# A change to a kernel

A Trainium2 kernel in raw Bass. Each change is traced through the code before it is run; then its result is given, and at the end why.

## The inputs

From the reference program:

~~~python
kernel_name = 'mk_seq_postln_d2_jaxref_r8_b3e881'
~~~

The reference program's inputs, by name, type and shape:

~~~text
L0_attn_x: float32 [16, 256, 128]
L0_attn_time_maa_x: float32 [1, 1, 128]
L0_attn_time_maa_w: float32 [1, 1, 128]
L0_attn_time_maa_k: float32 [1, 1, 128]
L0_attn_time_maa_v: float32 [1, 1, 128]
L0_attn_time_maa_r: float32 [1, 1, 128]
L0_attn_time_maa_g: float32 [1, 1, 128]
L0_attn_time_maa_w1: float32 [128, 160]
L0_attn_time_maa_w2: float32 [5, 32, 128]
L0_attn_time_decay: float32 [1, 1, 128]
L0_attn_time_decay_w1: float32 [128, 64]
L0_attn_time_decay_w2: float32 [64, 128]
L0_attn_W_r: float32 [128, 128]
L0_attn_W_k: float32 [128, 128]
L0_attn_W_v: float32 [128, 128]
L0_attn_W_g: float32 [128, 128]
L0_attn_W_o: float32 [128, 128]
L0_attn_ln_w: float32 [128]
L0_attn_ln_b: float32 [128]
L0_ffn_gate_w: float32 [8, 128]
L0_ffn_w1: float32 [8, 128, 512]
L0_ffn_b1: float32 [8, 512]
L0_ffn_w2: float32 [8, 512, 128]
L0_ffn_b2: float32 [8, 128]
L1_attn_Wq: float32 [128, 128]
L1_attn_Wk: float32 [128, 128]
L1_attn_Wv: float32 [128, 128]
L1_attn_cwq: float32 [128, 4]
L1_attn_cwk: float32 [128, 4]
L1_attn_cwv: float32 [128, 4]
L1_attn_Wb: float32 [128, 4]
L1_attn_Wid: float32 [128, 128]
L1_attn_alpha_id: float32 [4]
L1_attn_firs: float32 [4, 32, 3]
L1_attn_firl: float32 [4, 32, 63]
L1_attn_gW1: float32 [144, 128]
L1_attn_gb1: float32 [128]
L1_attn_gW2: float32 [128, 4]
L1_attn_gb2: float32 [4]
L1_attn_log_temp: float32 [4, 4]
L1_attn_floor_param: float32 [4, 4]
L1_attn_conv_res_logit: float32 [4]
L1_attn_o_norm_w: float32 [32]
L1_attn_Wo: float32 [128, 128]
L1_ffn_gate_w: float32 [128, 8]
L1_ffn_gate_b: float32 [8]
L1_ffn_w1: float32 [8, 128, 512]
L1_ffn_b1: float32 [8, 512]
L1_ffn_w2: float32 [8, 512, 128]
L1_ffn_b2: float32 [8, 128]
~~~

## The kernel

This version passes the check below. Parts that the changes do not touch are left out, as marked.

~~~python
from contextlib import ExitStack
import numpy as np
import concourse.bass as bass
from concourse import mybir
F32 = mybir.dt.float32
U32 = mybir.dt.uint32
I32 = mybir.dt.int32
ALU = mybir.AluOpType
ACT = mybir.ActivationFunctionType
AX_X = mybir.AxisListType.X
P = 128
SEQ = 256
# ... lines 13 to 15 left out
GTOK = GT * P
GSEQ = GTOK // SEQ
NG = TOK // GTOK
LN_EPS = 1e-5
NE, FC = 8, 4
REGION = TOK + P
DUMMY = NE * REGION // P
ROW = P + 2
# ... lines 24 to 30 left out
        self.sem, self.n = sem, 0
# ... lines 32 to 73 left out
def tile_table(v, then, run, C, cnt, over, base, skipped, le, lt, ef, ends, NT, route, s_ends):
# ... lines 75 to 79 left out
    v.tensor_copy(base[0][:, 4:], cnt[:])
    then(v.tensor_scalar(skipped[:], cnt[:], -1.0, float(REGION // P), ALU.mult, ALU.add))
    for q in range(3):
        a, b, d = base[q % 2], base[1 - q % 2], 1 << q
        then(v.tensor_tensor(b[:, 4:], a[:, 4:], a[:, 4 - d:4 + NE - d], ALU.add))
    j_of = C["tiles"][0:1, 0:NT]
    then(v.tensor_tensor(le[:], base[1][:, 4:].unsqueeze(1).broadcast_to([1, NT, NE]),
                         j_of.unsqueeze(2).broadcast_to([1, NT, NE]), ALU.is_le))
    v.tensor_reduce(ef[:, 0], le[:], AX_X, ALU.add)
    then(v.tensor_tensor(lt[:], le[:], skipped[:].unsqueeze(1).broadcast_to([1, NT, NE]), ALU.mult))
    then(v.tensor_reduce(ef[:, 1], lt[:], AX_X, ALU.add))
    then(v.tensor_tensor(ef[:, 1], ef[:, 1], j_of, ALU.add))
    then(v.tensor_scalar(ef[:, 0], ef[:, 0], float(NE - 1), None, ALU.min))
    then(v.tensor_scalar(ef[:, 1], ef[:, 1], float(DUMMY), None, ALU.min))
    v.tensor_copy(route["expert"][:], ef[:, 0])
    return v.tensor_copy(route["tile"][:], ef[:, 1])
def end_pads(eng, s_ends, ends, pad, regions, experts, s_pads):
    eng.wait_ge(s_ends, 1)
    for e in experts:
        end = eng.value_load(ends[0:1, e:e + 1], min_val=0, max_val=e * REGION + TOK)
        eng.dma_start(regions[bass.ds(end, P), :], pad[:]).then_inc(s_pads, 16)
def lion_stage(nc, sem, x_in, x_out, w, consts, route):
    where, columns = constant_columns("diag", "ident")
    D_MIX, D_DECAY, NF = 32, 64, 5
    PE8 = P + NE
    x_rows = x_in.rearrange("(g t p) c -> g p t c", t=GT, p=P)
    o_rows = x_out.rearrange("(g t p) c -> g p t c", t=GT, p=P)
    xT_rows = w["xT"].rearrange("p (g s t) -> g p s t", s=GSEQ, t=SEQ)
    v_dram = nc.dram_tensor("lion_values", (2 * GTOK, P), F32, kind="Internal").ap()
    v_rows = v_dram.rearrange("(b t p) c -> b p t c", b=2, p=P)
    v_chunks = v_dram.rearrange("(b m j) c -> b j m c", b=2, j=32)
    ctx = ExitStack()
    with ctx:
        def sb(name, shape, dt=F32):
            return ctx.enter_context(nc.sbuf_tensor("a_" + name, shape, dt))
        def bank(name, shape=(P, GTOK)):
            return ctx.enter_context(nc.psum_tensor("a_" + name, list(shape), F32))
# ... lines 117 to 123 stand in the diff
        decay = sb("decay", [P, 1])
        wT = sb("wT", [P, 5, P])
        lnwb = sb("lnwb", [P, 2])
        eps = sb("eps", [P, 2])
        xr = [sb(f"xr{i}", [P, GT, P]) for i in range(2)]
        xp = [sb(f"xp{i}", [P, GSEQ, SEQ + 2]) for i in range(2)]
        dx = sb("dx", [P, GTOK])
        nb = sb("nb", [P, GTOK])
        uf = sb("uf", [P, GTOK])
        ysb = sb("ysb", [P, GTOK])
        Ec = sb("Ec", [P, GSEQ, SEQ + 1])
        power = sb("power", [P, 1])
        vr = sb("vr", [P, GT])
# ... lines 137 to 143 stand in the diff
        ex = sb("ex", [P, 2, 2, GTOK])
        rk = [sb(f"rk{i}", [P, 4, GTOK]) for i in range(2)]
        kx = sb("kx", [P, 2, GTOK // 32, 4, 32])
        vx = [sb(f"vx{i}", [P, GTOK // 32, P]) for i in range(2)]
        vt = sb("vt", [P, GT, P])
        kt = sb("kt", [P, GT, P])
        st = [sb(f"st{i}", [P, GT, P]) for i in range(2)]
        at = [sb(f"at{i}", [P, 4, 2, P]) for i in range(2)]
        earlier = sb("earlier", [P, 32], U32)
        sq = sb("sq", [P, GTOK])
        sd = sb("sd", [P, GTOK])
        rs = sb("rs", [P, GTOK])
        gs = [sb(f"gs{i}", [P, GTOK]) for i in range(2)]
        th = sb("th", [P, GTOK])
        wv = sb("wv", [P, P])
        ya = sb("ya", [P, GTOK])
        yn = sb("yn", [P, GTOK])
        z = sb("z", [P, GT, P])
        bst = sb("bst", [P, GT, 6])
        mv = sb("mv", [P, GT, 2])
        rsv = sb("rsv", [P, GT])
        xo = [[sb(f"xo{i}{k}", [P, GT, ROW]) for k in range(2)] for i in range(2)]
        gw = sb("gw", [P, NE])
        won = sb("won", [P, P])
        woe = sb("woe", [P, P + NE])
        gsum = sb("gsum", [P, NE])
        xg = [sb(f"xg{i}", [P, GT, NE]) for i in range(2)]
        rl = sb("rl", [P, GT, NE])
        lg = sb("lg", [P, GT, NE])
        top = sb("top", [P, GT, 8])
        tex = sb("tex", [P, GT, 8])
        idx = sb("idx", [P, GT, 8], U32)
        idf = sb("idf", [P, 2, GT])
        pick = sb("pick", [P, 2, GT, NE])
        c0 = sb("c0", [P, 2 + GT, NE])
        c1 = sb("c1", [P, 2 + GT, NE])
        c2 = sb("c2", [P, 1 + GT, NE])
        run = sb("run", [P, NE])
        tok = sb("tok", [P, 2 * GT])
        pl = sb("pl", [P, GT, NE])
        mine = sb("mine", [P, 2, GT, NE])
        pf = sb("pf", [P, 2, GT])
        seat = [sb(f"seat{i}", [P, 2, GT], U32) for i in range(2)]
        se = sb("se", [P, GT])
        pad = sb("pad", [P, ROW])
        cnt = sb("cnt", [1, NE])
        over = sb("over", [1, NE, TOK // P])
        base = [sb(f"base{i}", [1, 4 + NE]) for i in range(2)]
        skipped = sb("skipped", [1, NE])
        le = sb("le", [1, NT_TOP2, NE])
        lt = sb("lt", [1, NT_TOP2, NE])
        ef = sb("ef", [1, 2, NT_TOP2])
        ends = sb("ends", [1, NE], I32)
# ... lines 197 to 203 stand in the diff
        s_h, s_ht, s_mm = sem("lion_mix_hidden"), sem("lion_mix_tanh"), sem("lion_mix_factors")
        s_xf, s_hd, s_hdt = sem("lion_factor_inputs"), sem("lion_decay_hidden"), sem("lion_decay_tanh")
        s_wd, s_ew = sem("lion_decay_logits"), sem("lion_decay_exp")
        s_nf, s_ex = sem("lion_running_sums"), sem("lion_decay_factors")
        s_rk, s_g, s_gs = sem("lion_r_k_projected"), sem("lion_gate_projected"), sem("lion_gate_silu")
        s_v, s_vt = sem("lion_v_projected"), sem("lion_v_rows")
        s_vd, s_vxp = [[sem(f"lion_v_{n}_{i}") for i in range(2)] for n in ("stored", "spread")]
        s_vz = sem("lion_v_zeros_set")
        s_kk, s_kd, s_ktp, s_kt = sem("lion_keys_scaled"), sem("lion_r_scaled"), sem("lion_keys_transposed"), sem("lion_key_rows")
        s_kx = [sem(f"lion_keys_spread_{i}") for i in range(2)]
        s_stp, s_st = sem("lion_states"), sem("lion_states_masked")
        s_sc, s_ata, s_atd = sem("lion_scores"), sem("lion_scores_copied"), sem("lion_diagonals_masked")
        s_y, s_sq = sem("lion_y"), sem("lion_y_squared")
        s_wvp, s_wv, s_ln = sem("lion_wv_product"), sem("lion_wv_copied"), sem("lion_norm_weights_halved")
        s_th = sem("lion_gate_tanh")
        s_var, s_sd, s_yn = sem("lion_y_variance"), sem("lion_y_deviation"), sem("lion_y_gated")
        s_o, s_z, s_lsd, s_xo = sem("lion_projected"), sem("lion_sum_stats"), sem("lion_sum_deviation"), sem("lion_rows_ready")
        s_out, s_lnv = [sem(f"lion_rows_out_{i}") for i in range(2)], sem("lion_y_logarithm")
        s_wg, s_wgc, s_xgp = sem("lion_gate_products"), sem("lion_gate_products_copied"), sem("lion_first_gate_sums")
        s_rl, s_top, s_tex, s_pick = sem("lion_gate_logits"), sem("lion_top_shifted"), sem("lion_top_exps"), sem("lion_picks")
        s_cnt, s_slot, s_scat, s_xb = sem("lion_counts"), sem("lion_slots"), [sem(f"lion_rows_scattered_{i}") for i in range(2)], sem("lion_second_rows")
        s_padr, s_ends, s_pads, s_mw = sem("lion_pad_row"), sem("lion_region_ends"), sem("lion_pads_out"), sem("lion_expert_weights_in")
        s_dve, s_pool = sem("lion_vector_steps"), sem("lion_pool_steps")
        by_group = lambda a: a.rearrange("p (j g) -> p g j", g=4)
        block = ctx.enter_context(nc.Block())
        @block.sync
        def _(sp):
            one = lambda rows, n: rows[n]
# ... lines 232 to 238 stand in the diff
                sp.dma_start(dst, src).then_inc(s_w, 16)
            for f in range(NF):
                r = D_MIX * f if f < 4 else D_DECAY
                sp.dma_start(maa_w2[r:r + D_MIX, f // 4, :], w["maa_w2"][f]).then_inc(s_w, 16)
            load_x(1)
            for b in range(2):
                sp.dma_start(xr[b][:], x_rows[b]).then_inc(s_xr[b], 16)
            sp.wait_ge(s_padr, 1)
            sp.dma_start(route["regions"][DUMMY * P:DUMMY * P + P], pad[:]).then_inc(s_pads, 16)
            def spread_values(n):
                b = n % 2
                sp.wait_ge(s_vt, n + 1)
                sp.dma_start(v_rows[b], vt[:]).then_inc(s_vd[b], 16)
                if n >= 2:
                    sp.wait_ge(s_y, n - 1)
                sp.wait_ge(s_vd[b], 16 * (n // 2) + 16)
                for h in range(4):
                    own = slice(32 * h, 32 * h + 32)
                    sp.dma_start(vx[b][own, :, own], v_chunks[b][:, :, own]).then_inc(s_vxp[b], 16)
            def store_rows(n):
                sp.wait_ge(s_xo, n + 1)
                sp.dma_start(o_rows[n], xo[n % 2][0][:, :, 0:P]).then_inc(s_out[n % 2], 16)
            sp.wait_ge(s_vz, 2)
            spread_values(0)
            for n in range(NG):
                if n + 1 < NG:
                    spread_values(n + 1)
                if n == 0:
                    sp.wait_ge(s_xf, NF)
                    sp.wait_ge(s_xgp, 1)
                    load_x(2)
                if n and n + 1 < NG:
                    sp.wait_ge(s_z, n)
                    sp.dma_start(xr[(n + 1) % 2][:], x_rows[n + 1]).then_inc(s_xr[(n + 1) % 2], 16)
                if n + 3 < NG:
                    sp.wait_ge(s_sc, 8 * n + 7)
                    load_x(n + 3)
                if n:
                    store_rows(n - 1)
                if n == NG - 3:
                    for dst, src in route["weights"]:
                        sp.dma_start(dst, src).then_inc(s_mw, 16)
            store_rows(NG - 1)
            end_pads(sp, s_ends, ends, pad, route["regions"], range(0, NE // 2), s_pads)
            for b in range(2):
# ... lines 284 to 290 stand in the diff
            mm = nc.tensor.matmul
            def keep_busy(out, a, k):
                for _ in range(k):
                    mm(out[:, 0:a.shape[1]], a[:, 0:P], a, start=True, stop=True, skip_group_check=True)
# ... lines 295 to 300 stand in the diff
            def first_factors(k):
                pe.wait_ge(s_ht, k + 1)
                for f, bank_f in enumerate((X0, X1)):
                    rows = slice(D_MIX * f, D_MIX * f + D_MIX)
                    mm(bank_f, maa_w2[rows, 0, :], hid1[rows, :], start=True, stop=True).then_inc(s_mm, 1)
            def next_factors(k):
                if k >= 2:
                    pe.wait_ge(s_lnv, k - 1)
                mm(X2, maa_w2[2 * D_MIX:3 * D_MIX, 0, :], hid1[2 * D_MIX:3 * D_MIX, :], start=True, stop=True).then_inc(s_mm, 1)
                pe.wait_ge(s_xf, NF * k + 1)
                mm(X0, maa_w2[3 * D_MIX:P, 0, :], hid1[3 * D_MIX:P, :], start=True, stop=True).then_inc(s_mm, 1)
# ... lines 312 to 324 stand in the diff
                i.then_inc(s_v, 1)
            def gate(k):
                if k >= 2:
                    pe.wait_ge(s_z, k - 1)
                mm(X2, wT[:, 3, :], xf[4][:], start=True, stop=True).then_inc(s_g, 1)
            def keys(k):
                pe.wait_ge(s_xf, NF * k + 5)
                mm(X1, wT[:, 1, :], xf[1][:], start=True, stop=True)
                pe.wait_ge(s_vt, k + 1)
                mm(X0, wT[:, 0, :], xf[3][:], start=True, stop=True).then_inc(s_rk, 1)
            def turn_keys(k):
                pe.wait_ge(s_kk, k + 1)
                for t in range(GT):
                    i = nc.tensor.transpose(X1[:, t * P:(t + 1) * P],
                                            rk[k % 2][:, 1 + 2 * (t % 2), t * P:(t + 1) * P], C["ident"])
                i.then_inc(s_ktp, 1)
            def states(k):
                pe.wait_ge(s_kt, k + 1)
                pe.wait_ge(s_gs, k + 1)
                for t in range(GT):
                    i = mm(X2[:, t * P:(t + 1) * P], kt[:, t ^ 1, :], vt[:, t ^ 1, :], start=True, stop=True)
                i.then_inc(s_stp, 1)
            def variance(n):
                pe.wait_ge(s_sq, n + 1)
                if n + 1 < NG:
                    pe.wait_ge(s_st, n + 2)
                mm(X2, C["mean8"], sq[:], start=True, stop=True).then_inc(s_var, 1)
            def project_out(n):
                pe.wait_ge(s_yn, n + 1)
                if n + 2 < NG:
                    pe.wait_ge(s_ew, n + 3)
                for t in range(GT - 1):
                    i = mm(X2[:, t * PE8:(t + 1) * PE8], yn[:, t * P:(t + 1) * P], woe[:], start=True, stop=True)
                i.then_inc(s_o, 1)
            def project_last():
                return mm(S4[:, GT - 1, 320:320 + PE8], yn[:, (GT - 1) * P:GTOK], woe[:], start=True, stop=True,
# ... lines 361 to 366 left out
            def count(out):
                mm(out[:, 0:GT * NE], C["before"], c0[:, 2:].rearrange("p t e -> p (t e)"),
                   start=True, stop=False, skip_group_check=True)
                return mm(out, C["ones"], c2[:].rearrange("p t e -> p (t e)"), start=False, stop=True, skip_group_check=True)
# ... lines 371 to 412 left out
            def step(n):
                more = n + 1 < NG
                for m in range(2 * GT):
# ... lines 416 to 451 left out
                    if m == 7 and not more:
                        pe.wait_ge(s_pick, n)
                        count(X1[:, 0:NE * (GT + 1)]).then_inc(s_cnt, 1)
                    if not more:
                        keep_busy(X0, con[:, 0:GTOK], 1)
# ... lines 457 to 461 left out
            pe.wait_ge(s_x[0], 16)
            x_logits(lambda t: S4[:, 2, NE * t:NE * t + NE], 0).then_inc(s_xgp, 1)
            first_factors(0)
            pe.wait_ge(s_wgc, 1)
            mm(S4[:, 1, 0:NE], won[:], gw[:], start=True, stop=True, skip_group_check=True)
            mm(S4[:, 1, NE:2 * NE], C["ones"], gw[:], start=True, stop=True,
               skip_group_check=True).then_inc(s_wg, 1)
            next_factors(0)
            decay_hidden(0)
            pe.wait_ge(s_wv, 2)
            pe.wait_ge(s_wgc, 2)
            logits_and_values(0)
            keys(0)
            gate(0)
            turn_keys(0)
            for n in range(NG):
                step(n)
            attend(NG - 1, 2 * GT - 1)
            keep_busy(X0, con[:, 0:GTOK], 1)
            variance(NG - 1)
            keep_busy(X0, con[:, 0:GTOK], 2)
            project_out(NG - 1)
            project_last().then_inc(s_rl, 1)
            pe.wait_ge(s_pick, NG)
            count(X1[:, 0:NE * (GT + 1)]).then_inc(s_cnt, 1)
        @block.gpsimd
        def _(pool):
            own = Steps(s_pool)
            def then(ins):
                pool.wait_ge(s_pool, own.mark(ins))
            for b in range(2):
                nc.gpsimd.memset(xp[b][:, :, 0:1], 0.0).then_inc(s_zero, 1)
                nc.gpsimd.memset(xp[b][:, :, SEQ + 1:SEQ + 2], 0.0).then_inc(s_zero, 1)
            nc.gpsimd.memset(eps[:], 64e-5).then_inc(s_zero, 1)
            nc.gpsimd.memset(power[:], -0.5).then_inc(s_zero, 1)
# ... lines 497 to 503 stand in the diff
                pool.wait_ge(s_slot, n + 1)
                for k in picks:
                    for t in range(GT):
                        nc.gpsimd.indirect_dma_start(route["regions"], bass.IndirectOffsetOnAxis(ap=seat[b][:, k, t:t + 1], axis=0),
                                                     xo[b][k][:, t, :], None).then_inc(s_scat[b], 16)
            def norm(n):
                b = n % 2
                pool.wait_ge(s_z, n + 1)
                then(nc.gpsimd.tensor_scalar(vr[:], mv[:, :, 1], LN_EPS, None, ALU.add))
                if n:
                    pool.wait_ge(s_pick, n)
                nc.gpsimd.tensor_tensor(rsv[:], vr[:], power[:].broadcast_to([P, GT]), ALU.pow).then_inc(s_lsd, 1)
                pool.wait_ge(s_lsd, n + 1)
                if n >= 2:
                    pool.wait_ge(s_out[b], 16 * (n // 2))
                    pool.wait_ge(s_scat[b], 32 * GT * (n // 2))
                for t in range(GT):
                    i = nc.gpsimd.tensor_scalar(xo[b][0][:, t, 0:P], z[:, t, :], mv[:, t, 0:1], rsv[:, t:t + 1],
                                                ALU.subtract, ALU.mult)
                i.then_inc(s_xo, 1)
                pool.wait_ge(s_xo, n + 1)
                nc.gpsimd.tensor_copy(xo[b][1][:, :, 0:P], xo[b][0][:, :, 0:P]).then_inc(s_xb, 1)
                pool.wait_ge(s_xb, n + 1)
            for b in range(2):
                nc.gpsimd.memset(vx[b][:], 0.0).then_inc(s_vz, 1)
            for n in range(NG - 1):
                if n:
                    norm(n - 1)
                if n >= 2:
                    scatter(n - 2)
                if n:
                    nc.gpsimd.drain()
            scatter(NG - 3, (0,))
            norm(NG - 2)
            scatter(NG - 3, (1,))
            nc.gpsimd.drain()
            scatter(NG - 2)
            norm(NG - 1)
            nc.gpsimd.drain()
            scatter(NG - 1)
            for b in range(2):
                pool.wait_ge(s_scat[b], 64 * NG)
        @block.scalar
        def _(act):
            act.wait_ge(s_w, NW)
            act.wait_ge(s_zero, NZ)
            op = nc.scalar.activation
            def spread(n, half):
                for h in range(4):
                    i = op(kx[:, 1, 8 * half:8 * half + 8, h, :],
                           rk[n % 2][:, 3, half * 256:half * 256 + 256].rearrange("p (c j) -> p c j", j=32),
                           ACT.Copy, scale=C["heads4"][:, h:h + 1])
                i.then_inc(s_kx[half], 1)
            def mix_hidden(k):
                act.wait_ge(s_h, k + 1)
# ... lines 559 to 565 stand in the diff
                    act.wait_ge(s_vd[(k - 1) % 2], 16 * ((k - 1) // 2) + 16)
                op(vt[:].rearrange("p t c -> p (t c)"), X0, ACT.Copy).then_inc(s_vt, 1)
            def decay_exp(k):
                act.wait_ge(s_wd, k + 1)
                op(ew[:], X2, ACT.Exp, bias=decay[:, 0:1]).then_inc(s_ew, 1)
            def decay_factors(k):
                act.wait_ge(s_nf, k + 1)
                op(ex[:, 0, :, :], E[:], ACT.Exp).then_inc(s_ex, 1)
                op(ex[:, 1, :, :], E[:], ACT.Exp, scale=-1.0).then_inc(s_ex, 1)
            def gate(k):
                act.wait_ge(s_g, k + 1)
                op(th[:], X2, ACT.Tanh, scale=0.5).then_inc(s_th, 1)
            def key_rows(k):
                act.wait_ge(s_ktp, k + 1)
                op(kt[:].rearrange("p t c -> p (t c)"), X1, ACT.Copy).then_inc(s_kt, 1)
            def next_spread(k):
                act.wait_ge(s_kk, k + 1)
                spread(k, 0)
            def top_exps(n):
                act.wait_ge(s_top, n + 1)
                op(tex[:], top[:], ACT.Exp).then_inc(s_tex, 1)
            def squares(n):
                act.wait_ge(s_y, n + 1)
                op(ysb[:], Y, ACT.Copy)
                op(sq[:], Y, ACT.Square).then_inc(s_sq, 1)
            def deviation(n):
                nc.scalar.preload_act_table_set("natural_log_exp_and_others")
                act.wait_ge(s_var, n + 1)
                op(sd[:], X2, ACT.Ln, bias=eps[:, 0:1]).then_inc(s_lnv, 1)
                act.wait_ge(s_lnv, n + 1)
                op(rs[:], sd[:], ACT.Exp, scale=-0.5).then_inc(s_sd, 1)
            def step(n):
                more = n + 1 < NG
                for m in range(2 * GT):
                    act.wait_ge(s_sc, 8 * n + m + 1)
                    op(at[m % 2][:], S4[:, :, 0:320].rearrange("p g (q k) -> p g q k", q=2)[:, :, :, 0:P], ACT.Copy
# ... lines 602 to 617 left out
                            decay_factors(n + 1)
                        elif m == 6:
                            next_spread(n + 1)
                        elif m == 7:
                            gate(n + 1)
                            key_rows(n + 1)
                            spread(n + 1, 1)
                    elif m == 7:
                        top_exps(n - 1)
            act.wait_ge(s_wvp, 1)
            op(wv[:], Y[:, 0:P], ACT.Copy).then_inc(s_wv, 1)
            act.wait_ge(s_wg, 1)
            op(won[:], S4[:, 0, 0:P], ACT.Copy).then_inc(s_wgc, 1)
            mix_hidden(0)
            act.wait_ge(s_wvp, 2)
            op(by_group(wT[:, 2, :]), Y[:, P:2 * P].rearrange("p (g j) -> p g j", g=4), ACT.Copy).then_inc(s_wv, 1)
            act.wait_ge(s_wg, 2)
            act.wait_ge(s_xgp, 1)
            op(woe[:, P:P + NE], S4[:, 1, 0:NE], ACT.Copy)
            op(xg[0][:].rearrange("p t e -> p (t e)"), S4[:, 2, 0:NE * GT], ACT.Copy)
            op(gsum[:], S4[:, 1, NE:2 * NE], ACT.Copy).then_inc(s_wgc, 1)
            decay_hidden(0)
            decay_exp(0)
            values(0)
            decay_factors(0)
            next_spread(0)
            gate(0)
            key_rows(0)
            spread(0, 1)
            for n in range(NG):
                step(n)
            squares(NG - 1)
            deviation(NG - 1)
            top_exps(NG - 1)
            end_pads(act, s_ends, ends, pad, route["regions"], range(NE // 2, NE), s_pads)
# ... lines 653 to 658 stand in the diff
            x3 = [a[:, :, 1:SEQ + 1] for a in xp]
            seqs = lambda a: a.rearrange("p (s t) -> p s t", s=GSEQ)
            def then(ins):
                dve.wait_ge(s_dve, own.mark(ins))
            def spread(n, half):
                for h in range(4):
                    i = v.tensor_scalar(kx[:, 0, 8 * half:8 * half + 8, h, :],
                                        rk[n % 2][:, 1, half * 256:half * 256 + 256].rearrange("p (c j) -> p c j", j=32),
                                        C["heads4"][:, h:h + 1], None, ALU.mult)
                i.then_inc(s_kx[half], 1)
            def mix_input(k):
                b = k % 2
                dve.wait_ge(s_x[b], 16 * (k // 2) + 16)
                then(v.tensor_tensor(seqs(nb[:]), xp[b][:, :, 0:SEQ], xp[b][:, :, 2:SEQ + 2], ALU.add))
                then(v.scalar_tensor_tensor(seqs(dx[:]), seqs(nb[:]), 0.5, x3[b], ALU.mult, ALU.subtract))
                v.scalar_tensor_tensor(seqs(xin[:]), seqs(dx[:]), maa[:, 0:1], x3[b], ALU.mult, ALU.add
                                       ).then_inc(s_xin, 1)
            def factor(f, k):
                dve.wait_ge(s_mm, NF * k + f + 1)
                u = (nb, uf)[f % 2]
                then(v.scalar_tensor_tensor(u[:], (X0, X1, X2, X0, X1)[f], maa[:, 1 + f:2 + f], dx[:], ALU.add, ALU.mult))
                v.tensor_tensor(seqs(xf[f][:]), seqs(u[:]), x3[k % 2], ALU.add).then_inc(s_xf, 1)
            def running_sums(k):
                dve.wait_ge(s_ew, k + 1)
                for s in range(GSEQ):
                    i = own.mark(v.tensor_tensor_scan(Ec[:, s, 1:SEQ + 1], ones[:], ew[:, s * SEQ:(s + 1) * SEQ], 0.0, ALU.mult, ALU.add))
                dve.wait_ge(s_dve, i)
                for d in range(2):
                    for s in range(GSEQ):
                        o, mid = 1 - d, SEQ // 2 + 1 - d
                        i = own.mark(v.tensor_scalar(E[:, d, s * SEQ:(s + 1) * SEQ], Ec[:, s, o:o + SEQ], Ec[:, s, mid:mid + 1],
                                                     -60.0, ALU.subtract, ALU.max))
                dve.wait_ge(s_dve, i)
                v.tensor_scalar(E[:], E[:], 60.0, None, ALU.min).then_inc(s_nf, 1)
            def gate(k):
                dve.wait_ge(s_th, k + 1)
                v.scalar_tensor_tensor(gs[k % 2][:], th[:], 1.0, X2, ALU.add, ALU.mult).then_inc(s_gs, 1)
            def scale_keys(k):
# ... lines 697 to 699 left out
                v.tensor_tensor(r[:, 1, :], X1, ex[:, 0, 0, :], ALU.mult)
                v.tensor_tensor(r[:, 3, :], X1, ex[:, 1, 1, :], ALU.mult).then_inc(s_kk, 1)
# ... lines 702 to 734 left out
            def choose(n):
# ... lines 736 to 750 left out
                then(v.tensor_tensor(c0[:, 2:], pick[:, 0], pick[:, 1], ALU.add))
                then(v.tensor_tensor(c1[:, 2:], c0[:, 2:], c0[:, 1:1 + GT], ALU.add))
                v.tensor_tensor(c2[:, 1:], c1[:, 2:], c1[:, 0:GT], ALU.add).then_inc(s_pick, 1)
# ... lines 754 to 757 left out
            def dispatch(n):
                b = n % 2
                then(v.tensor_tensor(mine[:], pick[:], pl[:].unsqueeze(1).broadcast_to([P, 2, GT, NE]), ALU.mult))
                then(v.tensor_reduce(pf[:], mine[:], AX_X, ALU.add))
                dve.wait_ge(s_tex, n + 1)
                then(v.tensor_reduce(se[:], tex[:], AX_X, ALU.add))
                then(v.reciprocal(se[:], se[:]))
                dve.wait_ge(s_xb, n + 1)
                for k in range(2):
                    v.tensor_tensor(xo[b][k][:, :, P + 1], tex[:, :, k], se[:], ALU.mult)
                    v.tensor_copy(xo[b][k][:, :, P], tok[:, GT * k:GT * k + GT])
                v.tensor_copy(seat[b][:], pf[:]).then_inc(s_slot, 1)
                dve.wait_ge(s_slot, n + 1)
                then(v.tensor_scalar(tok[:], tok[:], float(GTOK), None, ALU.add))
            counts = S4[:, 0, 320:320 + NE * (GT + 1)]
            def step(n):
                own.restart(dve)
                more = n + 1 < NG
                for m in range(2 * GT):
                    dve.wait_ge(s_ata, 8 * n + m + 1)
                    if m == 2 and n >= 2:
                        counted(counts)
                    if m == 5 and n:
                        last_sum(n - 1)
                    if m == 6 and more:
                        then(v.tensor_copy(xg[1 - n % 2][:], S4[:, :, 320:320 + NE]))
                    later = S4[:, :, 0:320].rearrange("p g (q k) -> p g q k", q=2)[:, :, :, P:P + 32]
                    v.copy_predicated(at[m % 2][:, :, :, 0:32], earlier[:].unsqueeze(1).unsqueeze(1).broadcast_to([P, 4, 2, 32]),
                                      later).then_inc(s_atd, 1)
                    if m == 0:
                        state_mask(n)
                        if n >= 2:
                            choose(n - 2)
                    elif m == 1:
                        spread(n, 1)
                        if more:
                            factor(0, n + 1)
                            factor(1, n + 1)
                    elif m == 2:
                        if more:
                            factor(2, n + 1)
                            factor(3, n + 1)
                    elif m == 3:
                        if n:
                            gated(n - 1)
                        if more:
                            factor(4, n + 1)
                        if not more:
                            dispatch(n - 2)
                    elif m == 4:
                        if more:
                            running_sums(n + 1)
                    elif m == 5:
                        if n:
# ... lines 812 to 824 stand in the diff
                        if more:
                            gate(n + 1)
                            if n + 2 < NG:
                                mix_input(n + 2)
                        else:
                            dve.wait_ge(s_cnt, 1)
                            counted(X1)
                            dispatch(n - 1)
            own.restart(dve)
            v.tensor_scalar(lnwb[:], lnwb[:], 0.5, None, ALU.mult)
            v.tensor_scalar(pad[:, P:P + 1], C["row"], float(SKIP), None, ALU.add).then_inc(s_padr, 1)
            v.tensor_copy(earlier[:], C["diag"][:, 0:32])
            v.tensor_copy(run[:], C["region"])
            v.tensor_copy(tok[:], C["token"])
            mix_input(0)
            for f in range(NF):
                factor(f, 0)
            running_sums(0)
            scale_keys(0)
            scale_r(0)
            dve.wait_ge(s_kk, 1)
            spread(0, 0)
            gate(0)
            mix_input(1)
            for n in range(NG):
                step(n)
            own.restart(dve)
            gated(NG - 1)
            dve.wait_ge(s_rl, 1)
            last_sum(NG - 1)
            sums(NG - 1)
            choose(NG - 1)
            dve.wait_ge(s_cnt, 2)
            counted(X1)
            dispatch(NG - 1)
            tile_table(v, then, run, C, cnt, over, base, skipped, le, lt, ef, ends, NT_TOP2, route, s_ends)
def expert_stage(nc, sem, tag, regions, dest, route, keep, NT, act_fn, consts, norm, early=()):
    where, columns = constant_columns("ident", "ident")
    NI, U = NT // 8, 8
# ... lines 864 to 866 left out
    with ctx:
        def sb(name, shape, dt=F32):
            return ctx.enter_context(nc.sbuf_tensor(f"{tag}x_{name}", shape, dt))
# ... lines 870 to 872 left out
        to = [sb(f"to{i}", [P, 1], U32) for i in range(U)]
# ... lines 874 to 876 left out
        vr = sb("vr", [P, U])
# ... lines 878 to 902 left out
        def _(sp):
# ... lines 904 to 906 left out
            sp.dma_start(ident[:], consts[:, columns]).then_inc(s_c, 16)
# ... lines 908 to 920 left out
        def _(pool):
# ... lines 922 to 932 left out
            def deviation(j, u):
                pool.wait_ge(s_z, j + 1)
                nc.gpsimd.tensor_scalar(vr[:, u:u + 1], mv[:, u, 1:2], LN_EPS, None, ALU.add).then_inc(s_vr, 1)
                pool.wait_ge(s_vr, j + 1)
                nc.gpsimd.tensor_tensor(rsv[:, u:u + 1], vr[:, u:u + 1], power[:], ALU.pow).then_inc(s_rs, 1)
# ... lines 938 to 1062 left out
def project_tables(nc, ctx, w, consts):
    where, columns = constant_columns("ident", "same32")
    def sb(name, shape):
        return ctx.enter_context(nc.sbuf_tensor("c_" + name, shape, F32))
    con = sb("con", [P, columns.stop - columns.start])
    t = {"C": {k: con[:, a:b] for k, (a, b) in where.items()},
         "wqkv": sb("wqkv", [P, 3, P]), "wb": sb("wb", [P, P]), "taps": sb("taps", [P, 4]),
         "tapr": sb("tapr", [P, 2, 4, P]), "fir": sb("fir", [P, 3]), "ident": sb("ident", [P, P])}
    loads = [(con[:], consts[:, columns]), (t["wqkv"][:], w["wqkv"]), (t["wb"][:], w["wb"]), (t["taps"][:], w["taps"]),
             (t["ident"][:], consts[:, constant_columns("ident", "ident")[1]]),
             (t["tapr"][:].rearrange("p k j c -> p (k j c)"), w["tapr"].broadcast_to([P, 8 * P])), (t["fir"][:], w["firs"])]
    return t, loads
def delta_project(nc, sem, keep, x_parts, xT_out, v_rows, s_rows, tables, w):
# ... lines 1076 to 1079 left out
    with ctx:
        def sb(name, shape, dt=F32):
            return ctx.enter_context(nc.sbuf_tensor("c_" + name, shape, dt))
# ... lines 1083 to 1092 left out
        pad = sb("pad", [P, GSEQ, SEQ + 3])
# ... lines 1094 to 1210 left out
        def _(pool):
            nc.gpsimd.memset(eps[:, 0:1], 1e-6).then_inc(s_set, 1)
            nc.gpsimd.memset(eps[:, 1:2], LN_EPS).then_inc(s_set, 1)
            for a in (pad, xT):
# ... lines 1215 to 1252 left out
        def _(act):
# ... lines 1254 to 1275 left out
            def next_rows(m, b, first=False):
# ... lines 1277 to 1280 left out
                op(pad[:, :, 3:SEQ + 3], seqs(B[3]), ACT.Copy).then_inc(s_pad, 1)
# ... lines 1282 to 1315 left out
        def _(dve):
# ... lines 1317 to 1341 left out
            def convolve_values(m):
                dve.wait_ge(s_pad, m + 1)
                then(v.tensor_scalar(seqs(cv[0][:]), pad[:, :, 0:SEQ], taps[:, 0:1], None, ALU.mult))
                for j in range(1, 4):
                    ins = v.scalar_tensor_tensor(seqs(cv[j % 2][:]), pad[:, :, j:SEQ + j], taps[:, j:j + 1],
# ... lines 1347 to 1401 left out
def delta_invert(nc, sem, keep, l_rows, later, loads):
    NB, LAGS = TOK // 32, 3
    ctx = ExitStack()
    with ctx:
        def sb(name, shape, dt=F32):
            return ctx.enter_context(nc.sbuf_tensor("i_" + name, shape, dt))
# ... lines 1408 to 1419 left out
        def _(sp):
            for dst, src in loads:
# ... lines 1422 to 1462 left out
        def _(act):
# ... lines 1464 to 1471 left out
            act.wait_ge(s_later, 16 * len(loads))
# ... lines 1473 to 1476 left out
            U = keep["A"][:].rearrange("p n s c -> p c (n s)")
# ... lines 1478 to 1506 left out
def gate_tables(nc, ctx, w, consts, route):
    where, columns = constant_columns("chunk_token", "ident")
    bc = lambda a, k: a.broadcast_to([P, k])
    def sb(name, width):
        return ctx.enter_context(nc.sbuf_tensor("g_" + name, [P, width], F32))
    con = sb("con", columns.stop - columns.start)
    t = {"C": {k: con[:, a:b] for k, (a, b) in where.items()}}
# ... lines 1514 to 1517 left out
    loads = [(con[:], consts[:, columns]), (t["eye32"][:], consts[:, constant_columns("eye32", "eye32")[1]]),
# ... lines 1519 to 1523 left out
             (t["ident_gate"][:, 0:P], consts[:, constant_columns("ident", "ident")[1]])]
    return t, loads
def gate_stage(nc, sem, keep, l_rows, v_rows, s_rows, xT_rows, tables, route):
# ... lines 1527 to 1532 left out
    with ctx:
        def sb(name, shape, dt=F32):
            return ctx.enter_context(nc.sbuf_tensor("g_" + name, shape, dt))
# ... lines 1536 to 1569 left out
        vr = sb("vr", [P, GT])
# ... lines 1571 to 1581 left out
        c0 = sb("c0", [P, 2 + GT, NE])
        c1 = sb("c1", [P, 2 + GT, NE])
        c2 = sb("c2", [P, 1 + GT, NE])
# ... lines 1585 to 1592 left out
        pad = sb("pad", [P, ROW])
# ... lines 1594 to 1596 left out
        base = [sb(f"base{i}", [1, 4 + NE]) for i in range(2)]
# ... lines 1598 to 1601 left out
        S, I, Z, W = [bank(name) for name in ("small", "identity", "sum", "wu_xy")]
# ... lines 1603 to 1636 left out
        def _(sp):
# ... lines 1638 to 1656 left out
            sp.dma_start(route["regions"][DUMMY * P:DUMMY * P + P], pad[:]).then_inc(s_pads, 16)
# ... lines 1658 to 1670 left out
            end_pads(sp, s_ends, ends, pad, route["regions"], range(0, NE // 2), s_pads)
# ... lines 1672 to 1674 left out
        def _(pe):
# ... lines 1676 to 1769 left out
            def count(n):
# ... lines 1771 to 1774 left out
                mm(zcnt[:, 0:GT * NE], C["before"], c0[:, 2:].rearrange("p t e -> p (t e)"),
                   start=True, stop=False, skip_group_check=True)
                mm(zcnt, C["ones"], c2[:].rearrange("p t e -> p (t e)"), start=False, stop=True,
# ... lines 1778 to 1888 left out
        def _(pool):
# ... lines 1890 to 1904 left out
            def deviations(n):
# ... lines 1906 to 1908 left out
                then(op.tensor_scalar(vr[:], mv[b][:, :, 1], LN_EPS, None, ALU.add))
                op.tensor_tensor(mg[b][:], mean.unsqueeze(2).broadcast_to([P, GT, NE]), gsum[:].unsqueeze(1).broadcast_to([P, GT, NE]),
                                 ALU.mult).then_inc(s_rsv, 1)
                power(rsv[b][:], vr[:], 0, GT).then_inc(s_rsv, 1)
# ... lines 1913 to 1915 left out
            def pick_sums(n):
                pool.wait_ge(s_pick, n + 1)
                then(op.tensor_tensor(c1[:, 2:], c0[:, 2:], c0[:, 1:1 + GT], ALU.add))
                op.tensor_tensor(c2[:, 1:], c1[:, 2:], c1[:, 0:GT], ALU.add).then_inc(s_pk, 1)
# ... lines 1920 to 1936 left out
            for a, value in ((stt[:], 0.0), (tiny[:, 0:1], 1e-30), (tiny[:, 1:2], 32.0 * LN_EPS), (powers[:, 0:1], -0.5), (powers[:, 1:2], -1.0), (c0[:, 0:2], 0.0),
                             (c1[:, 0:2], 0.0), (c2[:, 0:1], 0.0), (pad[:], 0.0), (base[0][:, 0:4], 0.0), (base[1][:, 0:4], 0.0)):
# ... lines 1939 to 1970 left out
        def _(act):
# ... lines 1972 to 2095 left out
            end_pads(act, s_ends, ends, pad, route["regions"], range(NE // 2, NE), s_pads)
        @block.vector
        def _(dve):
# ... lines 2099 to 2123 left out
            v.tensor_scalar(pad[:, P:P + 1], C["row"], float(SKIP), None, ALU.add).then_inc(s_padr, 1)
# ... lines 2125 to 2165 left out
            def choose(n):
                then(v.tensor_copy(idf[:], idx[:, :, 0]))
                v.tensor_tensor(c0[:, 2:], experts, of_tile(idf[:]), ALU.is_equal).then_inc(s_pick, 1)
# ... lines 2169 to 2171 left out
            def dispatch(n):
                b = n % 2
                dve.wait_ge(s_cnt, n + 1)
                then(v.tensor_tensor(pl[:], zcnt[:, 0:GT * NE].rearrange("p (t e) -> p t e", t=GT),
                                     run[:].unsqueeze(1).broadcast_to([P, GT, NE]), ALU.add))
                v.tensor_tensor(run[:], run[:], zcnt[:, GT * NE:], ALU.add).then_inc(s_got, 1)
                then(v.tensor_tensor(mine[:], c0[:, 2:], pl[:], ALU.mult))
                then(v.tensor_reduce(pf[:], mine[:], AX_X, ALU.add))
                if n >= 2:
                    dve.wait_ge(s_scat[b], 64 * (n // 2))
                v.tensor_copy(seat[b][:], pf[:]).then_inc(s_slot, 1)
# ... lines 2183 to 2197 left out
            for n in range(NG):
# ... lines 2199 to 2208 left out
                if n >= 2:
                    dispatch(n - 2)
# ... lines 2211 to 2245 left out
            dispatch(NG - 2)
# ... lines 2247 to 2251 left out
            then(v.tensor_tensor(c1[:, 2:], c0[:, 2:], c0[:, 1:1 + GT], ALU.add))
            v.tensor_tensor(c2[:, 1:], c1[:, 2:], c1[:, 0:GT], ALU.add).then_inc(s_pk, 1)
            last_tails(NG - 1)
            dispatch(NG - 1)
            dve.wait_ge(s_got, NG)
            tile_table(v, then, run, C, cnt, over, base, skipped, le, lt, ef, ends, NT, route, s_ends)
def delta_stage(nc, sem, held, x_parts, xT_rows, l_rows, v_rows, s_rows, tables, later, loads, w):
    with ExitStack() as ctx:
# ... lines 2260 to 2264 left out
        delta_invert(nc, sem, keep, l_rows, later, loads)
# ... lines 2266 to 2317 left out
def expert_tables(nc, ctx, tag, w, regions, NT, space=None):
    def sb(name, shape, dt=F32):
        return ctx.enter_context(nc.sbuf_tensor(f"{tag}k_{name}", shape, dt))
# ... lines 2321 to 2327 left out
    loads = [(k["w1"][:, e, 0:FC * P], w["w1"][:, e].rearrange("p f c -> p (f c)")) for e in range(NE)]
    loads += [(k["w2"][:, e], w["w2"][:, e]) for e in range(NE)]
    loads += [(k["w1"][:, :, FC * P:], w["b1"]),
              (k["b2"][:].rearrange("p e c -> p (e c)"),
               w["b2"].rearrange("e c -> (e c)").unsqueeze(0).broadcast_to([P, NE * P]))]
    route = {"weights": loads, "gate_w": w["gate_w"], "regions": regions, "expert": k["expert"], "tile": k["tile"],
             "tiles": NT, "gate_b": w["gate_b"] if "gate_b" in w else None}
    return k, route
def block_program(nc, ins, out, scratch):
# ... lines 2337 to 2340 left out
        def sem(name):
            sems.append(nc.alloc_semaphore(name=name))
            return sems[-1]
# ... lines 2344 to 2354 left out
    tables, early = project_tables(nc, outer, pick("c"), ins["consts"])
    with ExitStack() as ctx:
        keep, route = expert_tables(nc, ctx, "b", pick("b"), regions, NT_TOP2)
        stage(lion_stage, ins["x"], x1, pick("a"), ins["consts"], route)
        stage(expert_stage, "b", regions, chosen, route, keep, NT_TOP2, ACT.Relu, ins["consts"], False, early)
    with outer, ExitStack() as ctx:
        space = ctx.enter_context(nc.sbuf_tensor("space", [P, 3 * TOK], F32))
        keep, route = expert_tables(nc, ctx, "d", pick("d"), regions_d, NT_TOP1, space[:])
        with ExitStack() as inner:
# ... lines 2364 to 2366 left out
            later, loads = gate_tables(nc, inner, pick("c"), ins["consts"], route)
            stage(delta_stage, held, [x1, chosen[0:TOK], chosen[TOK:]], xT_rows, l_rows, v_rows, s_rows, tables, later, loads,
                  pick("c"))
            stage(gate_stage, held, l_rows, v_rows, s_rows, xT_rows, later, route)
        stage(expert_stage, "d", regions_d, out, route, keep, NT_TOP1, ACT.Gelu, ins["consts"], True)
def kernel(**inputs):
# ... lines 2373 to 2376 left out
    laid = {"x": given["L0_attn_x"].reshape(TOK, P),
            "consts": np.concatenate(list(shape_constants().values()), 1)}
    laid.update(host_layout(given))
    arrays, ins = {}, {}
    for name, a in laid.items():
        a = np.ascontiguousarray(a)
        arrays["in_" + name] = a
        ins[name] = nc.dram_tensor("in_" + name, a.shape, mybir.dt.from_np(a.dtype), kind="ExternalInput").ap()
# ... lines 2385 to 2392 left out
~~~

## The check

Each version is built for the chip and then run in the instruction-level simulator with its race detector on. The run must end, and the outputs must be finite and agree with the reference within bounds. A version can fail by a data race, a semaphore race, a deadlock, NaN or inf, wrong values, a read of memory that it has not written, or a refusal by the build. The simulator fills memory that was never written with NaN and refuses most reads of bytes that still belong to an earlier tile. The race detector takes semaphore waits and drains, with what follows from them, as order. Queue order serves between TensorE's matmuls and transposes, except in the row-tile case below; on another engine it does not order a compute instruction's write after an earlier compute instruction's read, whatever the distance. It also counts as data races, when nothing orders them, two engines on one PSUM bank and 32-partition quadrant, reads included; two matmuls from different row tiles of one tiling mode into one bank and quadrant; and two Pool instructions in which different Q7 cores both read or both write the same 16 partitions, the cores being counted from each operand's start partition. A wait on an engine's compute instruction covers its earlier compute instructions. Most reads of SBUF or PSUM bytes last written under another tensor's name are refused, padding included.

## Change 1, to the kernel above

~~~diff
--- before.py
+++ after.py
@@ -117,7 +117,7 @@
         con = sb("con", [P, columns.stop - columns.start])
         C = {k: con[:, a:b] for k, (a, b) in where.items()}
         maa = sb("maa", [P, 6])
-        maa_w1 = sb("maa_w1", [P, NF * D_MIX])
+        maa_w1 = sb("maa_w1", [P, 6 * D_MIX])
         maa_w2 = sb("maa_w2", [P, 2, P])
         dec_w1 = sb("dec_w1", [P, D_DECAY])
         dec_w2 = sb("dec_w2", [D_DECAY, P])
@@ -137,7 +137,7 @@
         xin = sb("xin", [P, GTOK])
         hid1 = sb("hid1", [P, GTOK])
         xf = [sb(f"xf{i}", [P, GTOK]) for i in range(NF)]
-        hdec = sb("hdec", [D_DECAY + D_MIX, GTOK])
+        hdec = sb("hdec", [P, GTOK])
         ew = sb("ew", [P, GTOK])
         ones = sb("ones", [P, SEQ])
         E = sb("E", [P, 2, GTOK])
@@ -197,7 +197,7 @@
         S4 = bank("scores", (P, 4, GTOK))
         Y = bank("y_bank")[:, :]
         X0, X1, X2 = [bank(f"free{i}")[:, :] for i in range(3)]
-        s_w, s_zero = sem("lion_weights_in"), sem("lion_constants_set")
+        s_w, s_zero, s_fz = sem("lion_weights_in"), sem("lion_constants_set"), sem("lion_factor_zeros_set")
         s_x = [sem(f"lion_rows_in_{i}") for i in range(2)]
         s_xr = [sem(f"lion_residual_in_{i}") for i in range(2)]
         s_xin = sem("lion_mix_input")
@@ -232,7 +232,7 @@
             load_x = lambda n: sp.dma_start(xp[n % 2][:, :, 1:SEQ + 1], xT_rows[n]).then_inc(s_x[n % 2], 16)
             sp.wait_ge(s_zero, 4)
             load_x(0)
-            loads = [(con[:], consts[:, columns]), (maa[:], w["maa"]), (maa_w1[:], w["maa_w1"]),
+            loads = [(con[:], consts[:, columns]), (maa[:], w["maa"]), (maa_w1[:, 0:NF * D_MIX], w["maa_w1"]),
                      (dec_w1[:], w["dec_w1"]), (dec_w2[:], w["dec_w2"]), (decay[:], w["decay"]),
                      (wT[:], w["wT"]), (woe[:, 0:P], w["wT"][:, 4, :]), (lnwb[:], w["lnwb"]), (gw[:], route["gate_w"])]
             for dst, src in loads:
@@ -284,7 +284,7 @@
                 sp.wait_ge(s_out[b], 16 * (NG // 2))
             sp.wait_ge(s_mw, 16 * len(route["weights"]))
             sp.wait_ge(s_pads, 16 * (1 + NE))
-        NZ = 7 + 6 + 2
+        NZ = 7 + 6 + 2 + 1
         NW = 16 * (10 + NF)
         @block.tensor
         def _(pe):
@@ -295,6 +295,7 @@
             pe.wait_ge(s_zero, NZ)
             keep_busy(X2, ones[:], 9)
             pe.wait_ge(s_w, NW)
+            pe.wait_ge(s_fz, 1)
             def mix_hidden(k):
                 pe.wait_ge(s_xin, k + 1)
                 mm(X1, maa_w1[:, 0:P], xin[:], start=True, stop=True).then_inc(s_h, 1)
@@ -312,13 +313,13 @@
             def decay_hidden(k):
                 pe.wait_ge(s_xf, NF * k + 2)
                 mm(X1[0:D_DECAY, :], dec_w1[:], xf[0][:], start=True, stop=True, skip_group_check=True)
-                mm(X1[D_DECAY:D_DECAY + D_MIX, :], maa_w1[:, P:P + D_MIX], xin[:], start=True, stop=True,
+                mm(X1[D_DECAY:P, :], maa_w1[:, P:P + 2 * D_MIX], xin[:], start=True, stop=True,
                    skip_group_check=True).then_inc(s_hd, 1)
             def logits_and_values(k):
                 pe.wait_ge(s_hdt, k + 1)
                 pe.wait_ge(s_xf, NF * k + 3)
                 mm(X2, dec_w2[:], hdec[0:D_DECAY, :], start=True, stop=True).then_inc(s_wd, 1)
-                mm(X1, maa_w2[D_DECAY:D_DECAY + D_MIX, 1, :], hdec[D_DECAY:D_DECAY + D_MIX, :], start=True, stop=True).then_inc(s_mm, 1)
+                mm(X1, maa_w2[D_DECAY:P, 1, :], hdec[D_DECAY:P, :], start=True, stop=True).then_inc(s_mm, 1)
                 pe.wait_ge(s_xf, NF * k + 4)
                 for t in range(GT):
                     i = mm(X0[:, t * P:(t + 1) * P], xf[2][:, t * P:(t + 1) * P], wT[:, 2, :], start=True, stop=True)
@@ -497,7 +498,8 @@
             nc.gpsimd.memset(ones[:], 1.0).then_inc(s_zero, 1)
             nc.gpsimd.memset(Ec[:, :, 0:1], 0.0).then_inc(s_zero, 1)
             nc.gpsimd.memset(base[0][:, 0:4], 0.0).then_inc(s_zero, 1)
-            for a in (c0[:, 0:2], c1[:, 0:2], c2[:, 0:1], pad[:], vr[:], base[1][:, 0:4]):
+            for a in (c0[:, 0:2], c1[:, 0:2], c2[:, 0:1], pad[:], vr[:], base[1][:, 0:4],
+                      maa_w1[:, NF * D_MIX:6 * D_MIX]):
                 nc.gpsimd.memset(a, 0.0).then_inc(s_zero, 1)
             def scatter(n, picks=(0, 1)):
                 b = n % 2
@@ -559,7 +561,7 @@
                 op(hid1[:], X1, ACT.Tanh).then_inc(s_ht, 1)
             def decay_hidden(k):
                 act.wait_ge(s_hd, k + 1)
-                op(hdec[:], X1[0:D_DECAY + D_MIX, :], ACT.Tanh).then_inc(s_hdt, 1)
+                op(hdec[:], X1, ACT.Tanh).then_inc(s_hdt, 1)
             def values(k):
                 act.wait_ge(s_v, k + 1)
                 if k:
@@ -653,6 +655,7 @@
         @block.vector
         def _(dve):
             v = nc.vector
+            v.memset(maa_w2[D_DECAY + D_MIX:P, 1, :], 0.0).then_inc(s_fz, 1)
             dve.wait_ge(s_w, NW)
             dve.wait_ge(s_zero, NZ)
             own = Steps(s_dve)
@@ -812,13 +815,13 @@
                             sums(n - 1)
                         if more:
                             scale_keys(n + 1)
+                            if n >= 2:
+                                dispatch(n - 2)
                     elif m == 6:
                         if more:
                             scale_r(n + 1)
                             dve.wait_ge(s_kk, n + 2)
                             spread(n + 1, 0)
-                            if n >= 2:
-                                dispatch(n - 2)
                         else:
                             choose(n - 1)
                     elif m == 7:
~~~

### Trace

1. The diff, hunk by hunk.
 - `maa_w1` grows from 160 to 192 columns.
 - `hdec` goes from 96 to 128 partitions.
 - Semaphore `s_fz` is new.
 - The `maa_w1` load targets columns 0:160.
 - `NZ` goes from 15 to 16.
 - PE gains `pe.wait_ge(s_fz, 1)`.
 - `decay_hidden` writes X1 partitions 64:128 (M=64), and the last factor contracts 64 rows (64:128).
 - Pool zeroes `maa_w1[:, 160:192]`, with an `s_zero` increment.
 - ACT takes tanh of all of X1 into `hdec`.
 - DVE zeroes `maa_w2[96:128, 1, :]`, with an `s_fz` increment.
 - `dispatch(n - 2)` moves from the end of m=6 to the end of m=5.

2. Space. `maa_w1` grows by 128 bytes per partition. `hdec` does not grow, because the same 2048 bytes were already reserved on every partition. The total cannot be formed from the printed lines, and the growth is small. One more semaphore brings lion's printed names to roughly 72, against the 256 on the core, of which some are reserved.

3. `s_zero` count. The printed Pool memsets are 4 on `xp`, then `eps`, `power`, `ones`, `Ec` and `base[0]`, which makes 9. The list now has 7 entries, so the total is 16 = 7+6+2+1. `sp.wait_ge(s_zero, 4)` still follows the four `xp` memsets, which stay first on the same engine. The constant agrees.

4. Are all 192 columns of `maa_w1` written before they are read? The DMA fills 0:160 and Pool fills 160:192, so the bytes are disjoint. PE passes `pe.wait_ge(s_zero, NZ)` and `pe.wait_ge(s_w, NW)` before `mix_hidden`. The load count is still 10+5, so NW stays 240. The operand `maa_w1[:, P:P + 2 * D_MIX]` is columns 128:192, exactly the end of the tensor.

5. `maa_w2[64:128, 1, :]`. The loads put f=0..3 in rows 0:128 of index 0. For f=4, r = 64 and f // 4 = 1, so rows 64:96 of index 1 are filled. The DVE memset covers rows 96:128 of index 1. Does it collide with the DMA, given that it comes before every DVE wait? The partitions differ from those of the f=4 load, and the columns differ from those of the f=3 load. PE waits for both `s_w` and `s_fz` before any use. The memset starts at partition 96 over 32 partitions, and it feeds no other DVE instruction.

6. Matmul legality. `mm(X1[D_DECAY:P, :], ...)` has K=128, M=64, and an output starting at partition 64, a permitted column position. Its partner writes 0:64. These are different column tiles with all rows, and the Trainium skill's PSUM page allows different column tiles in one bank on disjoint partitions. `start=True` clears only the quadrants written (2 and 3), so it leaves quadrants 0 and 1 of the partner alone.
 The last factor has lhsT and rhs both starting at row 64 with K=64 and N=512: one bank, matching row positions.

7. Row tiles. `dec_w2[:]` with `hdec[0:D_DECAY, :]` uses rows 0:64, and the next matmul uses rows 64:128. Both now belong to the 64-row mode, which is new. Do they share a bank? The first goes to X2 and the second to X1, which are separate banks. No printed matmul sends rows 0:64 to X1 or rows 64:128 to X2 in that mode. `first_factors` and `next_factors` are 32-row matmuls. The other X1 writers printed (`mix_hidden`, `decay_hidden`, `keys`) use 128 rows. No pair is formed.

8. Quadrant 3 of X1 is newly written by `decay_hidden` and newly read by ACT's tanh. Could an earlier X1 reader still be active? `pe.wait_ge(s_xf, NF * k + 2)` is met only after factor 1, which read all of X1 behind its `then`. The `hid1` tanh came before that, via `s_ht`. ACT reads after `s_hd`, and PE rewrites X1 only after `pe.wait_ge(s_hdt, k + 1)`. A full-bank writer in between would already have hit quadrants 0 to 2.
 Partitions 96:128 hold 0·xin = 0, whose tanh is 0, multiplied by zero weights. Values are unchanged and finite.

9. `hdec` reuse. ACT's write for k+1 waits for `s_hd` ≥ k+2. That increment sits on a PE instruction issued after `logits_and_values(k)`, and a wait on an engine's compute instruction covers its earlier compute instructions, so the new read of rows 96:128 is ordered too. Every row read is written by ACT first.

10. The moved `dispatch`, data. For n=2, `counted(counts)` at m=2 and `choose(0)` at m=0 come earlier in DVE order, so `pl` and `pick` are ready. The next `counted` is at m=2 of step 3. For n=NG-2 the call is still under `more`. For n=NG-1 the call at m=3 is unchanged. The calls therefore remain 0, 1, 2, … once each, and `tok` advances in the same order.
 Between the old and new places stand m=6's `xg` copy, `copy_predicated`, `scale_r` and `spread`. None of these writes `mine`, `pf`, `se`, `seat` or `tok`. The bodies of `last_sum`, `sums` and `scale_r` are left out.

11. The moved `dispatch`, progress. Can its waits block anything they depend on?
 - `s_xb` ≥ n-1 needs Pool's `norm(n-2)`. That needs `sums(n-2)` (step n-1, m=5), `choose(n-3)` (step n-1, m=0) and the scatters of `dispatch(n-4)` (step n-2). All lie behind DVE's position.
 - `s_tex` ≥ n-1 needs ACT's `top_exps(n-2)`, whose place for ordinary steps is in the left-out lines. The unchanged last step calls `dispatch(n - 2)` already at m=3, which suggests that call sits early. Even at ACT m=6 the printed needs are met: `s_kk` for `next_spread(n+1)` comes from `scale_keys(n+1)`, issued just before, and `s_atd` for m=5 precedes the branch. No cycle appears.

12. The moved `dispatch`, ordering. `seat[b]` and `xo[b]` are overwritten after `s_xb`. Pool posts that only after `pool.wait_ge(s_scat[b], 32 * GT * (n // 2))`, so the old scatters have finished. The `tex` reads precede `s_slot`, on which DVE itself waits, and the next `top_exps` follows a later `choose`. `scale_keys` leaves `r` with `s_kk`; `dispatch` touches neither `r` nor PSUM, and `dve.wait_ge(s_kk, n + 2)` still precedes `spread(n + 1, 0)`. `own` marks are consumed in issue order within one `restart` span.

13. Weighing. No fault was found in the padding or in the move. The riskiest new access is the 64-row read of `maa_w2` and `hdec`; it is closed by `pe.wait_ge(s_fz, 1)`, the `s_hdt` wait and the separate banks. The remaining doubt is the unseen place of `top_exps`. The version is expected to pass.

Verdict before the run: it passes the check (chance of passing: 88 in 100).

### Result

The version passed the check. It also gave the right result on a Trainium2 chip.

## Why change 1 passed

A near version failed with a semaphore race:

~~~text
SemaphoreRace: SP (I-53) waits for semaphore $101 lion_constants_set >= 4, which can be met by Pool (I-2844) (incremented it to 1), Pool (I-2845) (incremented it to 2), DVE (I-3669) (incremented it to 3), Pool (I-2846) (incremented it to 4) and also by Pool (I-2844) (incremented it to 1), Pool (I-2845) (incremented it to 2), Pool (I-2846) (incremented it to 4), Pool (I-2847) (incremented it to 5), Pool (I-2848) (incremented it to 6), Pool (I-2849) (incremented it to 7): on hardware the wait may pass after either.
~~~

From that version to this one:

~~~diff
--- before.py
+++ after.py
@@ -198,5 +198,5 @@
         Y = bank("y_bank")[:, :]
         X0, X1, X2 = [bank(f"free{i}")[:, :] for i in range(3)]
-        s_w, s_zero = sem("lion_weights_in"), sem("lion_constants_set")
+        s_w, s_zero, s_fz = sem("lion_weights_in"), sem("lion_constants_set"), sem("lion_factor_zeros_set")
         s_x = [sem(f"lion_rows_in_{i}") for i in range(2)]
         s_xr = [sem(f"lion_residual_in_{i}") for i in range(2)]
@@ -285,5 +285,5 @@
             sp.wait_ge(s_mw, 16 * len(route["weights"]))
             sp.wait_ge(s_pads, 16 * (1 + NE))
-        NZ = 7 + 6 + 2 + 2
+        NZ = 7 + 6 + 2 + 1
         NW = 16 * (10 + NF)
         @block.tensor
@@ -296,4 +296,5 @@
             keep_busy(X2, ones[:], 9)
             pe.wait_ge(s_w, NW)
+            pe.wait_ge(s_fz, 1)
             def mix_hidden(k):
                 pe.wait_ge(s_xin, k + 1)
@@ -655,5 +656,5 @@
         def _(dve):
             v = nc.vector
-            v.memset(maa_w2[D_DECAY + D_MIX:P, 1, :], 0.0).then_inc(s_zero, 1)
+            v.memset(maa_w2[D_DECAY + D_MIX:P, 1, :], 0.0).then_inc(s_fz, 1)
             dve.wait_ge(s_w, NW)
             dve.wait_ge(s_zero, NZ)
~~~

The easiest place to break was the DVE zeroing of `maa_w2[D_DECAY + D_MIX:P, 1, :]`, a second engine setting constants before any wait. It counts on its own semaphore: `.then_inc(s_fz, 1)`, met by `pe.wait_ge(s_fz, 1)` ahead of every matmul that reads `maa_w2`.

In the near version the same memset incremented `s_zero`. SP waits `sp.wait_ge(s_zero, 4)` for the four `xp` memsets on Pool. The message shows that wait met by three Pool increments plus DVE (I-3669), which made it 3, or by Pool increments alone. In the first case the fourth `xp` memset need not have run. That is the rule behind the message: an increment that a wait does not count, but that can stand in for one it counts, must be ordered after the wait or after the increments that it counts, and DVE's memset, issued before any wait, is ordered after neither. In the passing version all printed `s_zero` increments come from Pool: 4 + 5 + 7 = 16 = NZ, so the value 4 means the `xp` memsets.

With the near version's wait, `load_x(0)` could start before the last edge column was zeroed. Its DMA writes columns 1 to 256, while that memset writes column 257, so the bytes are disjoint. DVE's own `dve.wait_ge(s_zero, NZ)` counted all 17 there, before `mix_input`. Harm to values on a chip is therefore unlikely; not run.

The trace in hindsight. Step 3 decided it: it counts `s_zero` to 16 and says the four `xp` memsets "stay first on the same engine", so SP's wait for 4 is met only by them. It does not ask whether another engine could increment `s_zero`; step 5 quotes the separate `s_fz`. Steps 6 to 8 close the padding: column tiles on disjoint quadrants, the two 64-row tiles in X2 and X1, and the `s_hdt` wait.

Step 2's "roughly 72" holds: the printed lion semaphores are 66 names, seven of them pairs, which makes 73. Step 7's list of the other X1 writers is incomplete: `turn_keys` and `count` also write X1, with 128 rows, so its conclusion stands.

Steps 10 and 11 rested on left-out lines (`last_sum`, `sums`, `scale_r`, and the place of `top_exps`). The result settles those doubts: the moved `dispatch` neither deadlocked nor raced.

To carry over. When a memset on a second engine is added to a set of constants, check every lower-threshold wait on the semaphore it increments: if another engine's increment can stand in for one that the wait means, a separate semaphore cures it, and so does an order after that wait or after the increments that the wait counts.
